# Rebased semaphore counts in a raw multi-engine attention and FFN kernel, with starting credits for output and transpose hand-offs

A Trainium2 kernel in raw Bass, reviewed for correctness before it was run.

## The reference

~~~python
import numpy as np
import jax
import jax.numpy as jnp
def _softmax(x, axis=-1):
    return jax.nn.softmax(x, axis=axis)
def _gelu(x):
    return jax.nn.gelu(x, approximate=True)
def _silu(x):
    return jax.nn.silu(x)
def _sigmoid(x):
    return jax.nn.sigmoid(x)
def _layernorm(x, axis=-1, eps=1e-05):
    m = jnp.mean(x, axis=axis, keepdims=True)
    v = jnp.var(x, axis=axis, keepdims=True)
    return (x - m) / jnp.sqrt(v + eps)
def _scatter_add(tgt, idx, src, axis=0):
    return tgt.at[idx].add(src)
def _segment_sum(src, seg, n):
    return jax.ops.segment_sum(src, seg, n)
kernel_name = 'mk_sandwich_d1_jaxref_r8_3863aa'
def setup_inputs(seed: int=0):
    np.random.seed(seed)
    _w = jnp.asarray
    def _L0_attn_setup():
        import jax, jax.numpy as jnp
        import numpy as np
        D_MODEL = 128
        N_HEADS = 16
        D_HEAD = 64
        BATCH = 4
        SEQ = 256
        NEG = -1000000000.0
        key = jax.random.key(seed)
        k1, k2, k3, k4, k5 = jax.random.split(key, 5)
        x = jax.random.normal(k1, (BATCH, SEQ, D_MODEL), dtype=jnp.float32)
        std = 0.02
        wq = jax.random.normal(k2, (N_HEADS, D_HEAD, D_MODEL), dtype=jnp.float32) * std
        wk = jax.random.normal(k3, (N_HEADS, D_HEAD, D_MODEL), dtype=jnp.float32) * std
        wv = jax.random.normal(k4, (N_HEADS, D_HEAD, D_MODEL), dtype=jnp.float32) * std
        wo = jax.random.normal(k5, (D_MODEL, N_HEADS * D_HEAD), dtype=jnp.float32) * std
        return {'x': x, 'wq': wq, 'wk': wk, 'wv': wv, 'wo': wo}
    _L0_attn_in = _L0_attn_setup()
    def _L0_ffn_setup():
        import jax, jax.numpy as jnp
        import numpy as np
        DIM = 128
        HIDDEN = 384
        SCALE = 1.0 / 127.0
        def _dequant(w_int, dtype):
            return w_int.astype(dtype) * jnp.asarray(SCALE, dtype)
        key = jax.random.key(seed)
        k_x, k_g, k_u, k_d = jax.random.split(key, 4)
        x = jax.random.normal(k_x, (4, 256, DIM), dtype=jnp.float32)
        w_gate = jax.random.randint(k_g, (HIDDEN, DIM), -127, 128, dtype=jnp.int32)
        w_up = jax.random.randint(k_u, (HIDDEN, DIM), -127, 128, dtype=jnp.int32)
        w_down = jax.random.randint(k_d, (DIM, HIDDEN), -127, 128, dtype=jnp.int32)
        return {'x': x, 'w_gate': w_gate, 'w_up': w_up, 'w_down': w_down}
    _L0_ffn_in = _L0_ffn_setup()
    _d = {'L0_attn_x': _L0_attn_in['x'], 'L0_attn_wq': _L0_attn_in['wq'], 'L0_attn_wk': _L0_attn_in['wk'], 'L0_attn_wv': _L0_attn_in['wv'], 'L0_attn_wo': _L0_attn_in['wo'], 'L0_ffn_w_gate': _L0_ffn_in['w_gate'], 'L0_ffn_w_up': _L0_ffn_in['w_up'], 'L0_ffn_w_down': _L0_ffn_in['w_down']}
    _x0 = _d['L0_attn_x']
    _d['L0_attn_x'] = jax.random.normal(jax.random.fold_in(jax.random.key(seed), 1), (4, 1024, 128), dtype=_x0.dtype)
    del _x0
    return _d
def reference(L0_attn_x, L0_attn_wq, L0_attn_wk, L0_attn_wv, L0_attn_wo, L0_ffn_w_gate, L0_ffn_w_up, L0_ffn_w_down):
    def _L0_attn_ref(x, wq, wk, wv, wo):
        import jax, jax.numpy as jnp
        import numpy as np
        D_MODEL = 128
        N_HEADS = 16
        D_HEAD = 64
        BATCH = 4
        SEQ = 256
        NEG = -1000000000.0
        b, s, _ = x.shape
        scale = jnp.sqrt(jnp.asarray(D_HEAD, x.dtype))
        q = jnp.einsum('bsd,hed->bhse', x, wq)
        k = jnp.einsum('bsd,hed->bhse', x, wk)
        v = jnp.einsum('bsd,hed->bhse', x, wv)
        scores = jnp.einsum('bhse,bhte->bhst', q, k) / scale
        causal_mask = jnp.triu(jnp.ones((s, s), dtype=bool), k=1)
        scores = jnp.where(causal_mask, jnp.asarray(NEG, scores.dtype), scores)
        weights = jax.nn.softmax(scores, axis=-1)
        heads = jnp.einsum('bhst,bhte->bhse', weights, v)
        concat = heads.transpose(0, 2, 1, 3).reshape(b, s, N_HEADS * D_HEAD)
        return concat @ wo.T
    def _L0_ffn_ref(x, w_gate, w_up, w_down):
        import jax, jax.numpy as jnp
        import numpy as np
        DIM = 128
        HIDDEN = 384
        SCALE = 1.0 / 127.0
        def _dequant(w_int, dtype):
            return w_int.astype(dtype) * jnp.asarray(SCALE, dtype)
        wg = _dequant(w_gate, x.dtype)
        wu = _dequant(w_up, x.dtype)
        wd = _dequant(w_down, x.dtype)
        gate = jnp.einsum('bsd,hd->bsh', x, wg)
        up = jnp.einsum('bsd,hd->bsh', x, wu)
        h = jax.nn.silu(gate) * up
        return jnp.einsum('bsh,dh->bsd', h, wd)
    x = L0_attn_x
    x = x + _layernorm(_L0_attn_ref(_layernorm(x, axis=-1), L0_attn_wq, L0_attn_wk, L0_attn_wv, L0_attn_wo), axis=-1)
    x = x + _layernorm(_L0_ffn_ref(_layernorm(x, axis=-1), L0_ffn_w_gate, L0_ffn_w_up, L0_ffn_w_down), axis=-1)
    return x
_drawn_inputs = setup_inputs
def setup_inputs(seed=0):
    import zlib
    import numpy as np
    out = dict(_drawn_inputs(seed))
    spreads = {}
    factors = {}
    for name, (base, spread) in spreads.items():
        noise = np.random.default_rng([zlib.crc32(name.encode()), seed]).standard_normal(out[name].shape)
        drawn = base * np.exp(spread * noise) if base else spread * noise
        out[name] = jnp.asarray(drawn.astype(out[name].dtype))
    for name, factor in factors.items():
        out[name] = (out[name] * factor).astype(out[name].dtype)
    return out
~~~

## The kernel before

This version passed the check below.

~~~python
import numpy as np
import concourse.bass as bass
import concourse.mybir as mybir
from concourse.alu_op_type import AluOpType as ALU
from contextlib import ExitStack
F32 = mybir.dt.float32
F16 = mybir.dt.float16
BF16 = mybir.dt.bfloat16
I32 = mybir.dt.int32
ACT = mybir.ActivationFunctionType
AX_X = mybir.AxisListType.X
P = 128
SEQS, SEQ, DIM = 4, 1024, 128
HEADS, HEAD = 16, 64
HID = 384
PAIRS = HEADS // 2
BLOCKS = SEQ // P
CH = 512
HB = HID // P
EPS = 1e-5
W_SCALE = 64.0
Q_EVAC = 1.0 / (W_SCALE * 8)
K_EVAC = 1.0 / W_SCALE
ATT_EPS = EPS * (W_SCALE * W_SCALE) ** 2
FFN_DIV = 127.0
def step_groups(i):
    blocks = [(h, t) for h in range(2) for t in range(i + 1)]
    return [blocks[c:c + 4] for c in range(0, len(blocks), 4)]
STEPS = 2 * BLOCKS
GROUPS = [(s, blk) for s in range(STEPS) for blk in step_groups(s % BLOCKS)]
NG = len(GROUPS)
STEP_GROUPS = [[g for g in range(NG) if GROUPS[g][0] == s] for s in range(STEPS)]
POOL_GROUPS = [g for g in range(NG) if g % 4 == 2]
LAG = 1
BODY_TASKS = [
    ("q", 0, 0), None, ("k", 0, 0), ("v", 0, 0), ("q", 0, 1), ("o", 0, 0), ("k", 0, 1), ("v", 0, 1),
    ("q", 1, 0), ("o", 0, 1), ("k", 1, 0), ("v", 1, 0), ("q", 1, 1), ("o", 1, 0), ("k", 1, 1), ("v", 1, 1),
    ("o", 1, 1),
]
TASK_NO = {t: n for n, t in enumerate([t for t in BODY_TASKS if t])}
BODY_TASK_COUNT = len(TASK_NO)
W_TASKS = 8 + 3
X_TASKS = SEQS * SEQ // CH
FIRST_TASKS = 6
PRE_TASKS = W_TASKS + X_TASKS + FIRST_TASKS
FFN_TASKS = 2
def build(nc, x, wq, wk, wv, wo, wg, wu, wd, out):
    ctx = ExitStack()
    def sb(name, shape, dt):
        return ctx.enter_context(nc.sbuf_tensor(name, shape, dt))
    def pb(name, shape, dt):
        return ctx.enter_context(nc.psum_tensor(name, shape, dt))
    def sem(name):
        return ctx.enter_context(nc.semaphore(name))
    with ctx:
        x_sb = sb("x_sb", [P, SEQS * BLOCKS, DIM], F32)
        xT_hi = sb("xT_hi", [P, SEQS * SEQ], F16)
        xT_lo = sb("xT_lo", [P, SEQS * SEQ], F16)
        f_int = sb("f_int", [P, 3, HB * P], I32)
        wT_hi = sb("wT_hi", [P, 4, PAIRS * P], F16)
        wT_lo = sb("wT_lo", [P, 4, PAIRS * P], F16)
        fT = sb("fT", [P, 3, HB * P], F16)
        ident = sb("ident", [P, P], F32)
        ident_bf = sb("ident_bf", [P, P], BF16)
        causal = sb("causal", [P, P], BF16)
        zeros = sb("zeros", [P, CH], F16)
        minus_half = sb("minus_half", [P, 8], F32)
        q_hi = sb("q_hi", [P, 2, SEQ], F16)
        q_lo = sb("q_lo", [P, 2, SEQ], F16)
        k_hi = sb("k_hi", [P, 2, SEQ], F16)
        k_lo = sb("k_lo", [P, 2, SEQ], F16)
        v_hi = sb("v_hi", [P, 2, SEQ], F16)
        v_lo = sb("v_lo", [P, 2, SEQ], F16)
        probs = sb("probs", [P, 2, 2, SEQ], F32)
        negmax = sb("negmax", [P, 4, 2], F32)
        rowsum = sb("rowsum", [P, 4, 2], F32)
        recip = sb("recip", [P, 4, 2], F32)
        pT_hi = sb("pT_hi", [P, 4, CH], F16)
        pT_lo = sb("pT_lo", [P, 4, CH], F16)
        pT_f = sb("pT_f", [P, 2, CH], F32)
        o_n = sb("o_n", [P, BLOCKS, P], F32)
        stage = sb("stage", [P, 2, CH], F32)
        oT_hi = sb("oT_hi", [P, PAIRS * SEQ], F16)
        oT_lo = sb("oT_lo", [P, PAIRS * SEQ], F16)
        w_raw = oT_hi[:, :].bitcast(F32).rearrange("p (w r d) -> p w r d", w=4, r=PAIRS)
        f_raw = oT_lo[:, 0:2 * 3 * HB * P].bitcast(F32).rearrange("p (w c) -> p w c", w=3)
        bst = sb("bst", [P, 8, 6], F32)
        mv = sb("mv", [P, 8, 2], F32)
        veps = sb("veps", [P, 8], F32)
        rstd = sb("rstd", [P, 8], F32)
        yn = sb("yn", [P, 8, DIM], F32)
        x1 = sb("x1", [P, 8, DIM], F32)
        x1n = sb("x1n", [P, 8, DIM], F32)
        x1T_hi = sb("x1T_hi", [P, SEQ], F16)
        x1T_lo = sb("x1T_lo", [P, SEQ], F16)
        e_f = sb("e_f", [P, 2, CH], F32)
        d_f = sb("d_f", [P, 2, CH], F32)
        r_f = sb("r_f", [P, 2, CH], F32)
        g_f = sb("g_f", [P, 2, CH], F32)
        h_f = sb("h_f", [P, 2, CH], F32)
        h_hi = sb("h_hi", [P, 2, HB, CH], F16)
        h_lo = sb("h_lo", [P, 2, HB, CH], F16)
        res = sb("res", [P, 8, DIM], F32)
        scores = pb("scores", [P, 2, SEQ], F32)
        pT = pb("pT", [P, 2, CH], F32)
        o_ps = pb("o_ps", [P, CH], F32)
        misc = pb("misc", [P, CH], F32)
        dma_w = sem("dma_w")
        dma_f = sem("dma_f")
        dma_x = [sem(f"dma_x{i}") for i in range(4)]
        dma_out = sem("dma_out")
        const_made = sem("const_made")
        const_ready = sem("const_ready")
        f_cast = sem("f_cast")
        ln_x_stats = sem("ln_x_stats")
        ln_x_aggr = sem("ln_x_aggr")
        ln_x_veps = sem("ln_x_veps")
        ln_x_rstd = sem("ln_x_rstd")
        ln_x_done = sem("ln_x_done")
        bank_filled = sem("bank_filled")
        staged = sem("staged")
        hi_split = sem("hi_split")
        split_done = sem("split_done")
        scores_ready = sem("scores_ready")
        max_ready = sem("max_ready")
        probs_ready = sem("probs_ready")
        pT_filled = sem("pT_filled")
        pT_copied = sem("pT_copied")
        lo_by_vector = sem("lo_by_vector")
        lo_by_pool = sem("lo_by_pool")
        pv_done = sem("pv_done")
        recip_ready = sem("recip_ready")
        o_ready = sem("o_ready")
        y_ready = sem("y_ready")
        st1, ag1, ve1, rs1, yn1_done, x1_done = [sem(n) for n in ("st1", "ag1", "ve1", "rs1", "yn1_done", "x1_done")]
        st2, ag2, ve2, rs2, x1n_done = [sem(n) for n in ("st2", "ag2", "ve2", "rs2", "x1n_done")]
        st3, ag3, ve3, rs3, yn3_done, res_done = [sem(n) for n in ("st3", "ag3", "ve3", "rs3", "yn3_done", "res_done")]
        gu_ready, e_ready, d_ready, r_ready, g_ready, h_ready, hh_ready, hl_ready, z_ready = [sem(n) for n in (
            "gu_ready", "e_ready", "d_ready", "r_ready", "g_ready", "h_ready", "hh_ready", "hl_ready", "z_ready")]
        held = sem("held")
        RING = 4
        def task_count(n, seq, t):
            return n * BODY_TASK_COUNT + seq * FFN_TASKS + (PRE_TASKS + t + 1)
        pool_before = [len([q for q in POOL_GROUPS if q < g]) for g in range(NG + 1)]
        vec_before = [g - pool_before[g] for g in range(NG + 1)]
        def hi_count(n, seq, pools, tasks):
            return n * (len(POOL_GROUPS) + BODY_TASK_COUNT) + seq * FFN_TASKS + (PRE_HI + pools + tasks)
        PRE_HI = PRE_TASKS - 3
        def group_lo_ready(eng, n, g, before=0):
            if g < 0:
                g += NG
                if g in POOL_GROUPS:
                    eng.wait_ge(lo_by_pool, n * len(POOL_GROUPS) + (pool_before[g + 1] - len(POOL_GROUPS)) + 2)
                else:
                    eng.wait_ge(lo_by_vector, n * (NG - len(POOL_GROUPS)) + (vec_before[g + 1] - vec_before[NG]) + 2)
            elif g in POOL_GROUPS:
                eng.wait_ge(lo_by_pool, n * len(POOL_GROUPS) + pool_before[g + 1] + 2)
            else:
                eng.wait_ge(lo_by_vector, n * (NG - len(POOL_GROUPS)) + vec_before[g + 1] + 2)
        def hold(eng, semaphore, count):
            eng.wait_ge(semaphore, count)
            eng.sem_inc(held, 1)
        block = ctx.enter_context(nc.Block())
        @block.sync
        def _(sp):
            xv = x.rearrange("b (k p) d -> p (b k) d", p=P)
            for i in range(4):
                sp.dma_start(x_sb[:, i * 8:(i + 1) * 8, :], xv[:, i * 8:(i + 1) * 8, :]).then_inc(dma_x[i], 16)
                if i == 0:
                    for w, src in enumerate((wq, wk, wv)):
                        sp.dma_start(w_raw[:, w, :, :],
                                     src.rearrange("(r a) e d -> (a e) r d", a=2)).then_inc(dma_w, 16)
                    sp.dma_start(w_raw[:, 3, :, :], wo.rearrange("d (r c) -> d r c", c=P)).then_inc(dma_w, 16)
                    sp.dma_start(f_int[:, 0, :].rearrange("p (r d) -> p r d", d=DIM),
                                 wg.rearrange("(r p) d -> p r d", p=P)).then_inc(dma_f, 16)
                    sp.dma_start(f_int[:, 1, :].rearrange("p (r d) -> p r d", d=DIM),
                                 wu.rearrange("(r p) d -> p r d", p=P)).then_inc(dma_f, 16)
                    sp.dma_start(f_int[:, 2, :], wd).then_inc(dma_f, 16)
            with sp.Fori(0, SEQS) as seq:
                sp.wait_ge(res_done, seq * 2 + 2)
                sp.dma_start(out[bass.ds(seq, 1), :, :].rearrange("b (k p) d -> p (b k) d", p=P),
                             res[:, :, :]).then_inc(dma_out, 16)
            sp.wait_ge(dma_out, 16 * SEQS)
        @block.tensor
        def _(pe):
            mm = nc.tensor.matmul
            def task(count, before, fill):
                if before is not None:
                    pe.wait_ge(staged, before)
                fill().then_inc(bank_filled, 1)
            def transposes(srcs):
                def fill():
                    for c, s in enumerate(srcs):
                        last = nc.tensor.transpose(misc[:, c * P:(c + 1) * P], s, ident[:, :])
                    return last
                return fill
            def proj(kind, pair, seq, half):
                col = pair * P
                def fill():
                    if kind != "v":
                        w = "qk".index(kind)
                        rhs = (xT_hi[:, bass.ds(seq * SEQ + half * CH, CH)], xT_lo[:, bass.ds(seq * SEQ + half * CH, CH)])
                        lhs = (wT_hi[:, w, bass.ds(col, P)], wT_lo[:, w, bass.ds(col, P)])
                        mm(misc[:, :], lhs[0], rhs[0], start=True, stop=False)
                        mm(misc[:, :], lhs[0], rhs[1], start=False, stop=False)
                        return mm(misc[:, :], lhs[1], rhs[0], start=False, stop=True)
                    for c in range(4):
                        o = misc[:, c * P:(c + 1) * P]
                        tok = bass.ds(seq * SEQ + half * CH + c * P, P)
                        mm(o, xT_hi[:, tok], wT_hi[:, 2, bass.ds(col, P)], start=True, stop=False)
                        mm(o, xT_hi[:, tok], wT_lo[:, 2, bass.ds(col, P)], start=False, stop=False)
                        last = mm(o, xT_lo[:, tok], wT_hi[:, 2, bass.ds(col, P)], start=False, stop=True)
                    return last
                return fill
            def step_scores(s):
                buf, i = (s // BLOCKS) % 2, s % BLOCKS
                keys = (i + 1) * P
                qs = slice(i * P, (i + 1) * P)
                for c0 in range(0, keys, CH):
                    c1 = min(c0 + CH, keys)
                    last_chunk = c1 == keys
                    for n, (a, b) in enumerate(((q_hi, k_hi), (q_hi, k_lo), (q_lo, k_hi))):
                        for h in range(2):
                            r = slice(h * HEAD, (h + 1) * HEAD)
                            last = mm(scores[:, h, c0:c1], a[r, buf, qs], b[r, buf, c0:c1], start=(n == 0),
                                      stop=(n == 2 and not last_chunk))
                    if last_chunk:
                        for h in range(2):
                            mm(scores[:, h, i * P:keys], ident_bf[:, :], causal[:, :], start=False,
                               stop=True).then_inc(scores_ready, 1)
            done = 0
            pe.wait_ge(const_ready, 1)
            pe.wait_ge(dma_w, 64)
            for w in range(4):
                for half in range(2):
                    task(None, done if done else None, transposes(
                        [w_raw[:, w, half * 4 + c, :] for c in range(4)]))
                    done += 1
            pe.wait_ge(f_cast, 3)
            for f in range(3):
                task(None, done, transposes([f_raw[:, f, c * P:(c + 1) * P] for c in range(HB)]))
                done += 1
            for g in range(X_TASKS):
                pe.wait_ge(ln_x_done, g + 1)
                task(None, done, transposes([x1n[:, (g % 2) * 4 + c, :] for c in range(4)]))
                done += 1
            pe.wait_ge(split_done, W_TASKS + X_TASKS)
            for kind, half in (("q", 0), ("k", 0), ("v", 0), ("q", 1), ("k", 1), ("v", 1)):
                task(None, done, proj(kind, 0, 0, half))
                done += 1
            pe.wait_ge(split_done, PRE_TASKS - 4)
            step_scores(0)
            pe.sem_inc(pv_done, RING)
            pe.sem_inc(lo_by_vector, 2)
            pe.sem_inc(lo_by_pool, 2)
            pe.sem_inc(pT_copied, 2)
            with pe.Fori(0, SEQS) as seq:
                with pe.Fori(0, SEQS) as j:
                    n = pe.snap(seq * 4 + j)
                    task_no = 0
                    def pv(g):
                        s, blocks = GROUPS[g]
                        buf, i = (s // BLOCKS) % 2, s % BLOCKS
                        group_lo_ready(pe, n, g)
                        if g == STEP_GROUPS[s][0]:
                            pe.wait_ge(o_ready, n * STEPS + s)
                        for c, (h, t) in enumerate(blocks):
                            o = o_ps[:, h * HEAD:(h + 1) * HEAD]
                            col = slice(c * P, (c + 1) * P)
                            vs = slice(t * P + h * HEAD, t * P + (h + 1) * HEAD)
                            mm(o, pT_hi[:, g % RING, col], v_hi[:, buf, vs], start=(t == 0), stop=False)
                            mm(o, pT_hi[:, g % RING, col], v_lo[:, buf, vs], start=False, stop=False)
                            last = mm(o, pT_lo[:, g % RING, col], v_hi[:, buf, vs], start=False, stop=(t == i))
                        last.then_inc(pv_done, 1)
                    for s in range(STEPS):
                        u, i = s // BLOCKS, s % BLOCKS
                        nxt = s + 1
                        if nxt % BLOCKS == 0:
                            pe.wait_ge(split_done, task_count(n, seq, TASK_NO[("k", u, 0)]))
                        if nxt % BLOCKS == 4:
                            if u == 0:
                                pe.wait_ge(split_done, task_count(n, seq, -1))
                            else:
                                pe.wait_ge(split_done, task_count(n, seq, TASK_NO[("k", 0, 1)]))
                        pe.wait_ge(probs_ready, n * 2 * STEPS + (2 * s + 2))
                        step_scores(nxt)
                        t = BODY_TASKS[s]
                        if t:
                            kind, uu, half = t
                            if kind == "o":
                                pe.wait_ge(o_ready, n * STEPS + (uu * BLOCKS + half * 4 + 4))
                                fill = transposes([o_n[:, half * 4 + c, :] for c in range(4)])
                            else:
                                gp = n * 2 + (u + 1)
                                fill = proj(kind, gp % PAIRS, (gp // PAIRS) % SEQS, half)
                            task(None, task_count(n, seq, task_no - 1), fill)
                            task_no += 1
                        if i == 0 and s == 0:
                            pe.wait_ge(split_done, task_count(n, seq, -1))
                        if i == 0 and s == BLOCKS:
                            pe.wait_ge(split_done, task_count(n, seq, TASK_NO[("v", 0, 1)]))
                        for g in STEP_GROUPS[s]:
                            if g % BLOCKS >= 0:
                                pe.wait_ge(probs_ready, n * 2 * STEPS + (2 * s + 1 + GROUPS[g][1][-1][0]))
                            prev = g - 2
                            if (prev % NG) in POOL_GROUPS:
                                pe.wait_ge(pT_copied, n * NG + (prev + 1 + 2))
                            else:
                                group_lo_ready(pe, n, prev)
                            for c, (h, t) in enumerate(GROUPS[g][1]):
                                last = nc.tensor.transpose(pT[:, g % 2, c * P:(c + 1) * P],
                                                           probs[:, s % 2, h, t * P:(t + 1) * P], ident[:, :])
                            last.then_inc(pT_filled, 1)
                            if g >= LAG:
                                pv(g - LAG)
                    for g in range(NG - LAG, NG):
                        pv(g)
                    pe.wait_ge(o_ready, n * STEPS + STEPS)
                    task(None, task_count(n, seq, task_no - 1), transposes([o_n[:, 4 + c, :] for c in range(4)]))
                    task_no += 1
                    assert task_no == BODY_TASK_COUNT
                nb = pe.snap(seq * 4 + 4)
                pe.wait_ge(split_done, nb * BODY_TASK_COUNT + seq * FFN_TASKS + PRE_TASKS)
                pe.wait_ge(probs_ready, nb * 2 * STEPS + 2)
                for half in range(2):
                    for c in range(4):
                        tok = half * CH + c * P
                        o = scores[:, 0, half * CH + c * P:half * CH + (c + 1) * P]
                        for r in range(PAIRS):
                            w = slice(r * P, (r + 1) * P)
                            a = slice(r * SEQ + tok, r * SEQ + tok + P)
                            mm(o, oT_hi[:, a], wT_hi[:, 3, w], start=(r == 0), stop=False)
                            mm(o, oT_hi[:, a], wT_lo[:, 3, w], start=False, stop=False)
                            last = mm(o, oT_lo[:, a], wT_hi[:, 3, w], start=False, stop=(r == PAIRS - 1))
                    last.then_inc(y_ready, 1)
                for half in range(2):
                    pe.wait_ge(x1n_done, seq * 2 + half + 1)
                    task(None, nb * BODY_TASK_COUNT + seq * FFN_TASKS + (PRE_TASKS + half),
                         transposes([x1n[:, half * 4 + c, :] for c in range(4)]))
                for c in range(2 * HB):
                    half, hb = c // HB, c % HB
                    bank = 1 - c % 2
                    if hb == 0:
                        pe.wait_ge(split_done, nb * BODY_TASK_COUNT + seq * FFN_TASKS + (PRE_TASKS + half + 1))
                    if c >= 2:
                        pe.wait_ge(h_ready, seq * 2 * HB + c - 1)
                    elif c == 1:
                        pe.wait_ge(yn1_done, seq * 2 + 2)
                    for m in range(2):
                        o = scores[:, bank, m * CH:(m + 1) * CH]
                        w = fT[:, m, hb * P:(hb + 1) * P]
                        mm(o, w, x1T_hi[:, half * CH:(half + 1) * CH], start=True, stop=False)
                        last = mm(o, w, x1T_lo[:, half * CH:(half + 1) * CH], start=False, stop=True)
                    last.then_inc(gu_ready, 1)
                for half in range(2):
                    pe.wait_ge(hl_ready, seq * 2 * HB + (half + 1) * HB)
                    for c in range(4):
                        o = pT[:, half, c * P:(c + 1) * P]
                        col = slice(c * P, (c + 1) * P)
                        for hb in range(HB):
                            w = fT[:, 2, hb * P:(hb + 1) * P]
                            mm(o, h_hi[:, half, hb, col], w, start=(hb == 0), stop=False)
                            last = mm(o, h_lo[:, half, hb, col], w, start=False, stop=(hb == HB - 1))
                    last.then_inc(z_ready, 1)
                pe.wait_ge(yn3_done, seq * 2 + 2)
        @block.scalar
        def _(act):
            def copy_task(count_filled, slot, cols, scale, free):
                act.wait_ge(bank_filled, count_filled)
                if free is not None:
                    act.wait_ge(split_done, free)
                nc.scalar.activation(stage[:, slot, 0:cols], misc[:, 0:cols], ACT.Copy, scale=scale).then_inc(staged, 1)
            def task_copy(n, seq, t, kind):
                scale = {"q": Q_EVAC, "k": K_EVAC, "v": 1.0, "o": 1.0}[kind]
                copy_task(task_count(n, seq, t), (PRE_TASKS + t) % 2, CH, scale, task_count(n, seq, t - 2))
            def exp(n, s, first=False):
                def head(h):
                    i = s % BLOCKS
                    keys = (i + 1) * P
                    if first:
                        act.wait_ge(max_ready, h + 1)
                    else:
                        act.wait_ge(max_ready, n * 2 * STEPS + (2 * s + h + 1))
                        if h == 0:
                            act.wait_ge(pT_filled, n * NG + (STEP_GROUPS[s - 2][-1] + 1 if s >= 2 else 0))
                    nc.scalar.activation(probs[:, s % 2, h, 0:keys], scores[:, h, 0:keys], ACT.Exp,
                                         bias=negmax[:, s % 4, h:h + 1],
                                         accum_out=rowsum[:, s % 4, h:h + 1]).then_inc(probs_ready, 1)
                return head
            done = 0
            for w in range(4):
                for half in range(2):
                    copy_task(done + 1, done % 2, CH, W_SCALE, done - 1 if done >= 2 else None)
                    done += 1
            for f in range(3):
                copy_task(done + 1, done % 2, HB * P, 1.0, done - 1)
                done += 1
            for g in range(X_TASKS):
                copy_task(done + 1, done % 2, CH, 1.0, done - 1)
                done += 1
            for kind, half in (("q", 0), ("k", 0), ("v", 0), ("q", 1), ("k", 1), ("v", 1)):
                scale = {"q": Q_EVAC, "k": K_EVAC, "v": 1.0}[kind]
                copy_task(done + 1, done % 2, CH, scale, done - 1)
                done += 1
            first = exp(None, 0, first=True)
            first(0)
            first(1)
            with act.Fori(0, SEQS) as seq:
                with act.Fori(0, SEQS) as j:
                    n = act.snap(seq * 4 + j)
                    task_no = 0
                    def group_copy(g):
                        cols = len(GROUPS[g][1]) * P
                        act.wait_ge(pT_filled, n * NG + (g + 1))
                        if g in POOL_GROUPS:
                            k = pool_before[g]
                            act.wait_ge(lo_by_pool, n * len(POOL_GROUPS) + (k + 1))
                            nc.scalar.copy(pT_f[:, k % 2, 0:cols], pT[:, g % 2, 0:cols]).then_inc(pT_copied, 1)
                        else:
                            act.wait_ge(pv_done, n * NG + (g + 1))
                            nc.scalar.copy(pT_hi[:, g % RING, 0:cols], pT[:, g % 2, 0:cols]).then_inc(pT_copied, 1)
                    for s in range(STEPS):
                        nxt = exp(n, s + 1)
                        gs = STEP_GROUPS[s]
                        group_copy(gs[0])
                        nxt(0)
                        for g in gs[1:3]:
                            group_copy(g)
                        nxt(1)
                        for g in gs[3:]:
                            group_copy(g)
                        if BODY_TASKS[s]:
                            task_copy(n, seq, task_no, BODY_TASKS[s][0])
                            task_no += 1
                    task_copy(n, seq, task_no, "o")
                    task_no += 1
                nb = act.snap(seq * 4 + 4)
                for half in range(2):
                    t = nb * BODY_TASK_COUNT + seq * FFN_TASKS + (PRE_TASKS + half)
                    copy_task(t + 1, (PRE_TASKS + half) % 2, CH, 1.0, t - 1)
                for c in range(2 * HB):
                    act.wait_ge(gu_ready, seq * 2 * HB + c + 1)
                    if c >= 2:
                        act.wait_ge(d_ready, seq * 2 * HB + c - 1)
                    nc.scalar.activation(e_f[:, c % 2, :], scores[:, 1 - c % 2, 0:CH], ACT.Exp,
                                         scale=-1.0 / FFN_DIV).then_inc(e_ready, 1)
        @block.vector
        def _(dve):
            tt, ts = nc.vector.tensor_tensor, nc.vector.tensor_scalar
            def row_max(n, s):
                def head(h):
                    keys = (s % BLOCKS + 1) * P
                    if n is None:
                        dve.wait_ge(scores_ready, h + 1)
                    else:
                        dve.wait_ge(scores_ready, n * 2 * STEPS + (2 * s + h + 1))
                    nc.vector.tensor_reduce(negmax[:, s % 4, h:h + 1], scores[:, h, 0:keys], AX_X, ALU.max,
                                            negate=True).then_inc(max_ready, 1)
                return head
            for g in range(X_TASKS):
                if g % 2 == 0:
                    dve.wait_ge(dma_x[g // 2], 16)
                for c in range(4):
                    last = nc.vector.bn_stats(bst[:, (g % 2) * 4 + c, :], x_sb[:, g * 4 + c, :])
                last.then_inc(ln_x_stats, 1)
                dve.wait_ge(ln_x_stats, g + 1)
                if g >= 2:
                    dve.wait_ge(ln_x_rstd, g - 1)
                for c in range(4):
                    last = nc.vector.bn_aggr(mv[:, (g % 2) * 4 + c, :], bst[:, (g % 2) * 4 + c, :])
                last.then_inc(ln_x_aggr, 1)
                dve.wait_ge(ln_x_rstd, g + 1)
                dve.wait_ge(ln_x_aggr, g + 1)
                if g >= 2:
                    dve.wait_ge(bank_filled, W_TASKS + g - 1)
                for c in range(4):
                    k = (g % 2) * 4 + c
                    last = ts(x1n[:, k, :], x_sb[:, g * 4 + c, :], mv[:, k, 0:1], rstd[:, k:k + 1],
                              ALU.subtract, ALU.mult)
                last.then_inc(ln_x_done, 1)
            row_max(None, 0)(0)
            row_max(None, 0)(1)
            with dve.Fori(0, SEQS) as seq:
                with dve.Fori(0, SEQS) as j:
                    n = dve.snap(seq * 4 + j)
                    def group_lo(g):
                        if g in POOL_GROUPS:
                            return
                        cols = len(GROUPS[g][1]) * P
                        dve.wait_ge(pT_copied, n * NG + (g + 1 + 2))
                        tt(pT_lo[:, g % RING, 0:cols], pT[:, g % 2, 0:cols], pT_hi[:, g % RING, 0:cols],
                           ALU.subtract).then_inc(lo_by_vector, 1)
                    def reciprocal(s):
                        dve.wait_ge(probs_ready, n * 2 * STEPS + (2 * s + 2))
                        nc.vector.reciprocal(recip[:, s % 4, :], rowsum[:, s % 4, :]).then_inc(recip_ready, 1)
                    def normalise(s):
                        dve.wait_ge(recip_ready, n * STEPS + (s + 1))
                        dve.wait_ge(pv_done, n * NG + (STEP_GROUPS[s][-1] + 1 + RING))
                        if s % 4 == 0:
                            u, half = s // BLOCKS, (s % BLOCKS) // 4
                            before = (0, half) if u == 1 else None
                            if before:
                                dve.wait_ge(bank_filled, task_count(n, seq, TASK_NO[("o",) + before]))
                            else:
                                dve.wait_ge(bank_filled, task_count(n, seq, -1))
                        tt(o_n[:, s % BLOCKS, :].rearrange("p (h e) -> p h e", h=2),
                           o_ps[:, 0:P].rearrange("p (h e) -> p h e", h=2),
                           recip[:, s % 4, :].unsqueeze(2).to_broadcast([P, 2, HEAD]), ALU.mult).then_inc(o_ready, 1)
                    for s in range(STEPS):
                        nxt = row_max(n, s + 1)
                        gs = STEP_GROUPS[s]
                        nxt(0)
                        if s:
                            reciprocal(s - 1)
                        group_lo(gs[0])
                        if s:
                            normalise(s - 1)
                        nxt(1)
                        for g in gs[1:]:
                            group_lo(g)
                    reciprocal(STEPS - 1)
                    normalise(STEPS - 1)
                def layernorm_stats(count, stats, aggr, k0, src, free=None):
                    for c in range(4):
                        last = nc.vector.bn_stats(bst[:, k0 + c, :], src(c))
                    last.then_inc(stats, 1)
                    hold(dve, stats, count)
                    for c in range(4):
                        last = nc.vector.bn_aggr(mv[:, k0 + c, :], bst[:, k0 + c, :])
                    last.then_inc(aggr, 1)
                def apply_norm(done, dst, k0, src):
                    for c in range(4):
                        k = k0 + c
                        last = ts(dst[:, k, :], src(c), mv[:, k, 0:1], rstd[:, k:k + 1], ALU.subtract, ALU.mult)
                    last.then_inc(done, 1)
                def y_block(half):
                    return lambda c: scores[:, 0, half * CH + c * P:half * CH + (c + 1) * P]
                for half in range(2):
                    dve.wait_ge(y_ready, seq * 2 + half + 1)
                    layernorm_stats(seq * 2 + half + 1, st1, ag1, half * 4, y_block(half))
                for half in range(2):
                    dve.wait_ge(rs1, seq * 2 + half + 1)
                    dve.wait_ge(ag1, seq * 2 + half + 1)
                    apply_norm(yn1_done, yn, half * 4, y_block(half))
                for half in range(2):
                    dve.wait_ge(x1_done, seq * 2 + half + 1)
                    layernorm_stats(seq * 2 + half + 1, st2, ag2, half * 4, lambda c: x1[:, half * 4 + c, :])
                for half in range(2):
                    dve.wait_ge(rs2, seq * 2 + half + 1)
                    dve.wait_ge(ag2, seq * 2 + half + 1)
                    apply_norm(x1n_done, x1n, half * 4, lambda c: x1[:, half * 4 + c, :])
                for c in range(2 * HB):
                    k = seq * 2 * HB + c + 1
                    bank = 1 - c % 2
                    dve.wait_ge(e_ready, k)
                    nc.vector.tensor_scalar_add(d_f[:, c % 2, :], e_f[:, c % 2, :], 1.0).then_inc(d_ready, 1)
                    dve.wait_ge(d_ready, k)
                    nc.vector.reciprocal(r_f[:, c % 2, :], d_f[:, c % 2, :]).then_inc(r_ready, 1)
                    dve.wait_ge(r_ready, k)
                    tt(g_f[:, c % 2, :], scores[:, bank, 0:CH], r_f[:, c % 2, :], ALU.mult).then_inc(g_ready, 1)
                    dve.wait_ge(g_ready, k)
                    if c >= 2:
                        dve.wait_ge(hl_ready, k - 2)
                    nc.vector.scalar_tensor_tensor(out=h_f[:, c % 2, :], in0=scores[:, bank, CH:2 * CH],
                                                   scalar=1.0 / (FFN_DIV * FFN_DIV), in1=g_f[:, c % 2, :],
                                                   op0=ALU.mult, op1=ALU.mult).then_inc(h_ready, 1)
                def z_block(half):
                    return lambda c: pT[:, half, c * P:(c + 1) * P]
                for half in range(2):
                    dve.wait_ge(z_ready, seq * 2 + half + 1)
                    layernorm_stats(seq * 2 + half + 1, st3, ag3, half * 4, z_block(half))
                for half in range(2):
                    dve.wait_ge(rs3, seq * 2 + half + 1)
                    dve.wait_ge(ag3, seq * 2 + half + 1)
                    apply_norm(yn3_done, yn, half * 4, z_block(half))
        @block.gpsimd
        def _(pool):
            gp = nc.gpsimd
            hi_done = [0]
            gp.memset(ident[:, :], 0.0)
            gp.memset(ident_bf[:, :], 0.0)
            gp.memset(causal[:, :], 0.0)
            gp.memset(zeros[:, :], 0.0)
            gp.memset(minus_half[:, :], -0.5).then_inc(const_made, 1)
            pool.wait_ge(const_made, 1)
            for m in (ident, ident_bf):
                gp.affine_select(out=m[:, :], in_=m[:, :], compare_op=ALU.not_equal, fill=1.0, base=0,
                                 pattern=[[-1, P]], channel_multiplier=1)
            gp.affine_select(out=causal[:, :], in_=causal[:, :], compare_op=ALU.is_ge, fill=-1e30, base=0,
                             pattern=[[-1, P]], channel_multiplier=1).then_inc(const_ready, 1)
            pool.wait_ge(dma_f, 48)
            for f in range(3):
                gp.tensor_copy(f_raw[:, f, :], f_int[:, f, :]).then_inc(f_cast, 1)
            def split(src, hi, lo, hi_count, moving=False):
                pool.sem_inc(held, 1)
                if moving:
                    gp.tensor_tensor(hi, src, zeros[:, :], ALU.add).then_inc(hi_split, 1)
                else:
                    gp.tensor_scalar(hi, src, 1.0, 0.0, ALU.mult, ALU.add).then_inc(hi_split, 1)
                pool.wait_ge(hi_split, hi_count)
                return gp.tensor_tensor(lo, src, hi, ALU.subtract)
            def make_rstd(count, aggr, veps_sem, rs_sem, k0, eps):
                hold(pool, aggr, count)
                gp.tensor_scalar(veps[:, k0:k0 + 4], mv[:, k0:k0 + 4, 1], eps, None, ALU.add).then_inc(veps_sem, 1)
                pool.wait_ge(veps_sem, count)
                gp.tensor_tensor(rstd[:, k0:k0 + 4], veps[:, k0:k0 + 4], minus_half[:, 0:4],
                                 ALU.pow).then_inc(rs_sem, 1)
            done = 0
            for w in range(4):
                for half in range(2):
                    pool.wait_ge(staged, done + 1)
                    dst = slice(half * CH, (half + 1) * CH)
                    split(stage[:, done % 2, :], wT_hi[:, w, dst], wT_lo[:, w, dst], done + 1).then_inc(split_done, 1)
                    done += 1
            hi_done = done
            for f in range(3):
                pool.wait_ge(staged, done + 1)
                gp.tensor_scalar(fT[:, f, :], stage[:, done % 2, 0:HB * P], 1.0, 0.0, ALU.mult,
                                 ALU.add).then_inc(split_done, 1)
                done += 1
            for g in range(X_TASKS + 1):
                if g < X_TASKS:
                    make_rstd(g + 1, ln_x_aggr, ln_x_veps, ln_x_rstd, (g % 2) * 4, EPS)
                if g >= 1:
                    pool.wait_ge(staged, done + 1)
                    dst = slice((g - 1) * CH, g * CH)
                    hi_done += 1
                    split(stage[:, done % 2, :], xT_hi[:, dst], xT_lo[:, dst], hi_done).then_inc(split_done, 1)
                    done += 1
            for kind, half in (("q", 0), ("k", 0), ("v", 0), ("q", 1), ("k", 1), ("v", 1)):
                pool.wait_ge(staged, done + 1)
                hi, lo = {"q": (q_hi, q_lo), "k": (k_hi, k_lo), "v": (v_hi, v_lo)}[kind]
                dst = slice(half * CH, (half + 1) * CH)
                hi_done += 1
                split(stage[:, done % 2, :], hi[:, 0, dst], lo[:, 0, dst], hi_done).then_inc(split_done, 1)
                done += 1
            assert done == PRE_TASKS and hi_done == PRE_HI
            with pool.Fori(0, SEQS) as seq:
                with pool.Fori(0, SEQS) as j:
                    n = pool.snap(seq * 4 + j)
                    task_no = 0
                    pools = 0
                    def split_task(t, pools):
                        kind, uu, half = [b for b in BODY_TASKS if b][t]
                        pool.wait_ge(staged, task_count(n, seq, t))
                        src = stage[:, (PRE_TASKS + t) % 2, :]
                        if kind == "o":
                            if uu == 0:
                                pool.wait_ge(y_ready, seq * 2)
                            dst = bass.ds(j * 2 * SEQ + (uu * SEQ + half * CH), CH)
                            hi, lo = oT_hi[:, dst], oT_lo[:, dst]
                        else:
                            a, b = {"q": (q_hi, q_lo), "k": (k_hi, k_lo), "v": (v_hi, v_lo)}[kind]
                            dst = slice(half * CH, (half + 1) * CH)
                            hi, lo = a[:, 1 - uu, dst], b[:, 1 - uu, dst]
                            if half == 0:
                                if kind == "v":
                                    pool.wait_ge(pv_done, n * NG + (NG // 2 * uu + RING))
                                else:
                                    pool.wait_ge(scores_ready, n * 2 * STEPS + (2 * BLOCKS * uu))
                        split(src, hi, lo, hi_count(n, seq, pools, t + 1), kind == "o").then_inc(split_done, 1)
                    for s in range(STEPS):
                        for g in STEP_GROUPS[s]:
                            if g in POOL_GROUPS:
                                cols = len(GROUPS[g][1]) * P
                                pool.wait_ge(pT_copied, n * NG + (g + 1 + 2))
                                pool.wait_ge(pv_done, n * NG + (g + 1))
                                pools += 1
                                split(pT_f[:, (pools - 1) % 2, 0:cols], pT_hi[:, g % RING, 0:cols],
                                      pT_lo[:, g % RING, 0:cols],
                                      hi_count(n, seq, pools, task_no)).then_inc(lo_by_pool, 1)
                        if BODY_TASKS[s]:
                            split_task(task_no, pools)
                            task_no += 1
                    split_task(task_no, pools)
                    task_no += 1
                nb = pool.snap(seq * 4 + 4)
                for half in range(2):
                    make_rstd(seq * 2 + half + 1, ag1, ve1, rs1, half * 4, ATT_EPS)
                for half in range(2):
                    pool.wait_ge(yn1_done, seq * 2 + half + 1)
                    gp.tensor_tensor(x1[:, half * 4:half * 4 + 4, :],
                                     x_sb[:, bass.ds(seq * 8 + half * 4, 4), :],
                                     yn[:, half * 4:half * 4 + 4, :], ALU.add).then_inc(x1_done, 1)
                for half in range(2):
                    make_rstd(seq * 2 + half + 1, ag2, ve2, rs2, half * 4, EPS)
                for half in range(2):
                    pool.wait_ge(staged, nb * BODY_TASK_COUNT + seq * FFN_TASKS + (PRE_TASKS + half + 1))
                    dst = slice(half * CH, (half + 1) * CH)
                    split(stage[:, (PRE_TASKS + half) % 2, :], x1T_hi[:, dst], x1T_lo[:, dst],
                          hi_count(nb, seq, 0, half + 1)).then_inc(split_done, 1)
                for c in range(2 * HB):
                    half, hb = c // HB, c % HB
                    k = seq * 2 * HB + c + 1
                    hold(pool, h_ready, k)
                    gp.tensor_scalar(h_hi[:, half, hb, :], h_f[:, c % 2, :], 1.0, 0.0, ALU.mult,
                                     ALU.add).then_inc(hh_ready, 1)
                    pool.wait_ge(hh_ready, k)
                    gp.tensor_tensor(h_lo[:, half, hb, :], h_f[:, c % 2, :], h_hi[:, half, hb, :],
                                     ALU.subtract).then_inc(hl_ready, 1)
                for half in range(2):
                    make_rstd(seq * 2 + half + 1, ag3, ve3, rs3, half * 4, EPS * FFN_DIV * FFN_DIV)
                for half in range(2):
                    pool.wait_ge(yn3_done, seq * 2 + half + 1)
                    pool.wait_ge(dma_out, seq * 16)
                    gp.tensor_tensor(res[:, half * 4:half * 4 + 4, :], x1[:, half * 4:half * 4 + 4, :],
                                     yn[:, half * 4:half * 4 + 4, :], ALU.add).then_inc(res_done, 1)
_INS = ["L0_attn_x", "L0_attn_wq", "L0_attn_wk", "L0_attn_wv", "L0_attn_wo",
        "L0_ffn_w_gate", "L0_ffn_w_up", "L0_ffn_w_down"]
def kernel(**inputs):
    import concourse.bacc as _bacc
    from concourse.bass_utils import run_bass_kernel_spmd as _run
    nc = _bacc.Bacc("TRN2", target_bir_lowering=False, num_devices=1)
    arrays, args = {}, []
    for name in _INS:
        a = np.ascontiguousarray(inputs[name])
        arrays[f"in_{name}"] = a
        args.append(nc.dram_tensor(f"in_{name}", a.shape, mybir.dt.from_np(a.dtype), kind="ExternalInput").ap())
    out = nc.dram_tensor("out_0", (SEQS, SEQ, DIM), F32, kind="ExternalOutput").ap()
    build(nc, *args, out)
    r = _run(nc, [arrays], core_ids=[0])
    return r.results[0]["out_0"]
~~~

## The change

The kernel runs a causal attention layer and a gated FFN on five engines synchronised by hand-written semaphores. This revision removes the loop waits whose threshold was zero on the first trip. `dma_out`, `o_ready`, `pT_filled` and `y_ready` each receive a starting credit before the main loops, and every wait on them is raised by the same amount. The `scores_ready` wait is raised by one and uses the count that the first score step has already produced.

~~~diff
--- before.py
+++ after.py
@@ -163,8 +163,9 @@
         block = ctx.enter_context(nc.Block())
         @block.sync
         def _(sp):
             xv = x.rearrange("b (k p) d -> p (b k) d", p=P)
+            sp.sem_inc(dma_out, 16)
             for i in range(4):
                 sp.dma_start(x_sb[:, i * 8:(i + 1) * 8, :], xv[:, i * 8:(i + 1) * 8, :]).then_inc(dma_x[i], 16)
                 if i == 0:
                     for w, src in enumerate((wq, wk, wv)):
@@ -179,9 +180,9 @@
             with sp.Fori(0, SEQS) as seq:
                 sp.wait_ge(res_done, seq * 2 + 2)
                 sp.dma_start(out[bass.ds(seq, 1), :, :].rearrange("b (k p) d -> p (b k) d", p=P),
                              res[:, :, :]).then_inc(dma_out, 16)
-            sp.wait_ge(dma_out, 16 * SEQS)
+            sp.wait_ge(dma_out, 16 * (SEQS + 1))
         @block.tensor
         def _(pe):
             mm = nc.tensor.matmul
             def task(count, before, fill):
@@ -253,8 +254,11 @@
             pe.sem_inc(pv_done, RING)
             pe.sem_inc(lo_by_vector, 2)
             pe.sem_inc(lo_by_pool, 2)
             pe.sem_inc(pT_copied, 2)
+            pe.sem_inc(o_ready, 1)
+            pe.sem_inc(pT_filled, 1)
+            pe.sem_inc(y_ready, 1)
             with pe.Fori(0, SEQS) as seq:
                 with pe.Fori(0, SEQS) as j:
                     n = pe.snap(seq * 4 + j)
                     task_no = 0
@@ -262,9 +266,9 @@
                         s, blocks = GROUPS[g]
                         buf, i = (s // BLOCKS) % 2, s % BLOCKS
                         group_lo_ready(pe, n, g)
                         if g == STEP_GROUPS[s][0]:
-                            pe.wait_ge(o_ready, n * STEPS + s)
+                            pe.wait_ge(o_ready, n * STEPS + (s + 1))
                         for c, (h, t) in enumerate(blocks):
                             o = o_ps[:, h * HEAD:(h + 1) * HEAD]
                             col = slice(c * P, (c + 1) * P)
                             vs = slice(t * P + h * HEAD, t * P + (h + 1) * HEAD)
@@ -287,9 +291,9 @@
                         t = BODY_TASKS[s]
                         if t:
                             kind, uu, half = t
                             if kind == "o":
-                                pe.wait_ge(o_ready, n * STEPS + (uu * BLOCKS + half * 4 + 4))
+                                pe.wait_ge(o_ready, n * STEPS + (uu * BLOCKS + half * 4 + 4 + 1))
                                 fill = transposes([o_n[:, half * 4 + c, :] for c in range(4)])
                             else:
                                 gp = n * 2 + (u + 1)
                                 fill = proj(kind, gp % PAIRS, (gp // PAIRS) % SEQS, half)
@@ -314,9 +318,9 @@
                             if g >= LAG:
                                 pv(g - LAG)
                     for g in range(NG - LAG, NG):
                         pv(g)
-                    pe.wait_ge(o_ready, n * STEPS + STEPS)
+                    pe.wait_ge(o_ready, n * STEPS + (STEPS + 1))
                     task(None, task_count(n, seq, task_no - 1), transposes([o_n[:, 4 + c, :] for c in range(4)]))
                     task_no += 1
                     assert task_no == BODY_TASK_COUNT
                 nb = pe.snap(seq * 4 + 4)
@@ -381,9 +385,9 @@
                         act.wait_ge(max_ready, h + 1)
                     else:
                         act.wait_ge(max_ready, n * 2 * STEPS + (2 * s + h + 1))
                         if h == 0:
-                            act.wait_ge(pT_filled, n * NG + (STEP_GROUPS[s - 2][-1] + 1 if s >= 2 else 0))
+                            act.wait_ge(pT_filled, n * NG + (STEP_GROUPS[s - 2][-1] + 1 + 1 if s >= 2 else 1))
                     nc.scalar.activation(probs[:, s % 2, h, 0:keys], scores[:, h, 0:keys], ACT.Exp,
                                          bias=negmax[:, s % 4, h:h + 1],
                                          accum_out=rowsum[:, s % 4, h:h + 1]).then_inc(probs_ready, 1)
                 return head
@@ -410,9 +414,9 @@
                     n = act.snap(seq * 4 + j)
                     task_no = 0
                     def group_copy(g):
                         cols = len(GROUPS[g][1]) * P
-                        act.wait_ge(pT_filled, n * NG + (g + 1))
+                        act.wait_ge(pT_filled, n * NG + (g + 1 + 1))
                         if g in POOL_GROUPS:
                             k = pool_before[g]
                             act.wait_ge(lo_by_pool, n * len(POOL_GROUPS) + (k + 1))
                             nc.scalar.copy(pT_f[:, k % 2, 0:cols], pT[:, g % 2, 0:cols]).then_inc(pT_copied, 1)
@@ -535,9 +539,9 @@
                     last.then_inc(done, 1)
                 def y_block(half):
                     return lambda c: scores[:, 0, half * CH + c * P:half * CH + (c + 1) * P]
                 for half in range(2):
-                    dve.wait_ge(y_ready, seq * 2 + half + 1)
+                    dve.wait_ge(y_ready, seq * 2 + (half + 1 + 1))
                     layernorm_stats(seq * 2 + half + 1, st1, ag1, half * 4, y_block(half))
                 for half in range(2):
                     dve.wait_ge(rs1, seq * 2 + half + 1)
                     dve.wait_ge(ag1, seq * 2 + half + 1)
@@ -645,9 +649,9 @@
                         pool.wait_ge(staged, task_count(n, seq, t))
                         src = stage[:, (PRE_TASKS + t) % 2, :]
                         if kind == "o":
                             if uu == 0:
-                                pool.wait_ge(y_ready, seq * 2)
+                                pool.wait_ge(y_ready, seq * 2 + 1)
                             dst = bass.ds(j * 2 * SEQ + (uu * SEQ + half * CH), CH)
                             hi, lo = oT_hi[:, dst], oT_lo[:, dst]
                         else:
                             a, b = {"q": (q_hi, q_lo), "k": (k_hi, k_lo), "v": (v_hi, v_lo)}[kind]
@@ -656,9 +660,9 @@
                             if half == 0:
                                 if kind == "v":
                                     pool.wait_ge(pv_done, n * NG + (NG // 2 * uu + RING))
                                 else:
-                                    pool.wait_ge(scores_ready, n * 2 * STEPS + (2 * BLOCKS * uu))
+                                    pool.wait_ge(scores_ready, n * 2 * STEPS + (2 * BLOCKS * uu + 1))
                         split(src, hi, lo, hi_count(n, seq, pools, t + 1), kind == "o").then_inc(split_done, 1)
                     for s in range(STEPS):
                         for g in STEP_GROUPS[s]:
                             if g in POOL_GROUPS:
@@ -701,9 +705,9 @@
                 for half in range(2):
                     make_rstd(seq * 2 + half + 1, ag3, ve3, rs3, half * 4, EPS * FFN_DIV * FFN_DIV)
                 for half in range(2):
                     pool.wait_ge(yn3_done, seq * 2 + half + 1)
-                    pool.wait_ge(dma_out, seq * 16)
+                    pool.wait_ge(dma_out, seq * 16 + 16)
                     gp.tensor_tensor(res[:, half * 4:half * 4 + 4, :], x1[:, half * 4:half * 4 + 4, :],
                                      yn[:, half * 4:half * 4 + 4, :], ALU.add).then_inc(res_done, 1)
 _INS = ["L0_attn_x", "L0_attn_wq", "L0_attn_wk", "L0_attn_wv", "L0_attn_wo",
         "L0_ffn_w_gate", "L0_ffn_w_up", "L0_ffn_w_down"]
~~~

## The check

The check is the build for the chip, then a run in the instruction-level simulator with its race detector on. The run must end, and the outputs must be finite and agree with the reference within bounds. The ways it can end:

A. it passes
B. a data race: two accesses to the same memory (SBUF, PSUM or DRAM) that nothing orders, a PSUM bank conflict among them
C. a semaphore race: a wait that different increments can meet, or an increment or clear that is not ordered with a wait and can change what the wait sees
D. deadlock or hang: instructions wait on each other for ever, whether the build finds the cycle, the simulator stops, or the run times out
E. NaN or inf turns up in an output or on the way
F. wrong values: finite, but they differ from the reference by more than the check allows
G. a read of memory that was never written or still holds another tile's data, or an access out of bounds
H. the build refuses the kernel: no space, an operand or instruction that the hardware rules do not allow, or a check of the builder such as low-precision accumulation
I. the chip stops the program with an error

## The review, before the run

The change touches only semaphore counts, so the risks are a wait that was not rebased, a threshold that is never reached, or a credit that meets a wait meant for real work.

**`dma_out`.** `sp.sem_inc(dma_out, 16)` plus four output DMAs gives 80, and the last wait is `16 * (SEQS + 1)` = 80. Pool waits for `seq * 16 + 16`.
- On trip 0 it waits for 16. Only the credit can meet this, because the first output DMA needs `res_done` >= 2, and that is produced after this wait.
- On trip 1 it waits for 32, the credit plus DMA 0, so `res` is not overwritten while it is being stored. DMA k+1 waits on `res_done`, which follows Pool's wait for DMA k, so two output DMAs never share the count in flight.

**`o_ready`.** PE adds 1, and DVE adds 1 per `normalise`. All three waits are on PE and are rebased: `(s + 1)`, `(... + 4 + 1)` and `(STEPS + 1)`.
- At n=0, s=0 the wait for 1 is met by PE's own credit.
- DVE's first increment needs `pv_done` >= 0+1+4 = 5, which means the credit `RING` plus `pv(0)`. It therefore cannot stand in for the credit.
- At step s the threshold still means that s earlier normalisations are done, which protects `o_ps`.

**`pT_filled`.** PE adds 1, then 1 per group. There are two waits, both on ACT.
- `group_copy` uses `g + 1 + 1`.
- In `exp`, the expression `STEP_GROUPS[s - 2][-1] + 1 + 1 if s >= 2 else 1` parses as (…+2) or 1. For s=1 it gives n*NG+1, which means all groups of earlier trips are transposed. This protects `probs[:, 1]` as before.

The exp before the loop does not use this semaphore.

**`y_ready`.** PE adds 1, then 2 per sequence. DVE waits for `seq * 2 + (half + 1 + 1)`, which matches 1 + 2·seq + half + 1. Pool waits for `seq * 2 + 1`, so the previous sequence's output projection has finished reading `oT_hi/oT_lo`. On sequence 0 the credit meets it.

**`scores_ready`.** This one is raised without a credit, so it is the likeliest place for a hang.
- `step_scores(0)` gives 2 before the loop, and each step adds 2.
- For uu=0 the threshold is 32n+1, the first head of step 16n. PE issues that step before the loop or at s=15 of the trip before.
- For uu=1 the threshold is 32n+17, the first head of step 8, issued at s=7.
- Pool has already waited on `staged` for the same q or k task. PE fills that task only after `step_scores(1)` or `step_scores(9)`, so the higher count is already implied.
- It is stricter than the old wait and still covers the last reads of the q/k buffer being replaced.

**Placement of the credits.** The PE credits follow the existing `pe.sem_inc(pT_copied, 2)`, before the loops. No wait in the preamble of another engine depends on them, so no cycle appears. PE already mixed sequencer increments with its own matmul increments on `pv_done`, and a PE credit with another engine's increments on `lo_by_vector`, `lo_by_pool` and `pT_copied`.

**Unchanged.** Buffers, banks, shapes, dtypes, numerics and the semaphore count are untouched. The new wait values are affine in the same loop variables and remain small.

**Least trusted place.** `sp.sem_inc(dma_out, 16)` puts an engine increment on a DMA semaphore. The Trainium skill's DMA page advises dedicating a semaphore to DMA, zero at first DMA use, and waiting for multiples of 16. The multiples hold here. The zero start does not, so a strict tool could object. SP program order places the credit before every output DMA, so the count itself is unambiguous.

Chances: A 87%, B 2%, C 4%, D 3%, E 0.5%, F 1%, G 0.5%, H 1.5%, I 0.5%.

Forecast: A.

## The result

The version passed the check.

## Which parts matter

Each of these was run through the same check:

- the change without its part at lines 257 to 266 (from `with pe.Fori(0, SEQS) as seq:`) of the kernel before: deadlocked ("DeadlockException: Deadlock detected! / simulate(): machine quiescent with 22 timeline(s) still parked — deadlock: /   core 0 I-2143: parked on SemWait { wait: SyncWait { sync_type: semaphore, id: 122, ant_name: Some("pT_filled"), wait_mode: sem_ge_reg, wait_value: None, wait_reg: Some("Activation_tmp_2139") }, receive_overhead_ns: 4 }")
- the change without its part at lines 291 to 318 (from `pe.wait_ge(o_ready, n * STEPS + (uu * BLOCKS + half * 4 + 4))`) of the kernel before: failed with a data race ("RaceCondition: Single-core race (core 0) / WRITE(o_n) without proper synchronization with prior op READ(o_n) which is PE instruction #957, but this WRITE is only synchronized with PE instructions through #953. / Prior Instruction I-1716 :  PE Matmult out=[dt.float32@misc_set+384:[[512, 128], [1, 128]]] in=[dt.float32@ident_set:[[128, 128], [1, 128]], dt.float32@o_n_set+896:[[1024, 128], [1, 128]]] start_tensor_calc=True stop_tensor_calc=True is_transpose=True tile_size=(128, 128) tile_position=(0, 0)  update:S[bank_filled]++1")
- the change without its part at lines 385 to 414 (from `act.wait_ge(pT_filled, n * NG + (STEP_GROUPS[s - 2][-1] + 1 if s >= 2 `) of the kernel before: read memory that it had not written, or went out of bounds ("RuntimeError: Attempt to read data for psum tensor pT (id: 2) accessed memory that's uninitialized")

## Why

The version passes because each credit added before the loops is matched by every wait on that semaphore, and the one wait raised without a credit asks for a count that is already implied. Runs with parts left out decide this for `pT_filled` and for part of `o_ready`.

**`pT_filled`.** PE adds 1 before the loops and 1 per group. ACT waits with `n * NG + (g + 1 + 1)`, so group 0 of the first trip needs 2, the credit plus its own transposes.
- With the old ACT waits kept, group 0 needs only 1, which the credit meets. ACT can then read `pT` before PE has written it. That run stopped with "psum tensor pT (id: 2) accessed memory that's uninitialized".
- With the PE credits and the rebased `pv` wait left out together, ACT still wants 2. In ACT's code, `group_copy(gs[0])` stands before `nxt(0)`. In PE's code, group 0's transposes bring the count to 1, and the next step then waits for `probs_ready` 4 before it goes on. The exps that would supply this come after ACT's parked copy. ACT waits for PE and PE for ACT, and the tool names `pT_filled` with an Activation register.
- Over 16 trips of NG = 40 groups the count reaches 641. The last group's threshold is 600 + 41 = 641.

**`o_ready`.** PE adds 1 and each `normalise` adds 1. The tail wait `n * STEPS + (STEPS + 1)` means that all 16 normalisations of the trip are done before the last `o_n` transposes.
- With the "o" task wait and the tail wait both left at their old values, the tail wait is met by the credit and 15 normalisations. The pv wait of step 15 already guarantees that many, so nothing covers the sixteenth.
- The race fits this place. The prior read is at `o_n_set+896`, which is block 7, and it writes `misc_set+384`, which is c = 3. DVE's last `normalise` waits on `pv_done` of the trip's final group. The four transposes follow that group's matmuls, which matches a write synchronised through #953 against a read at #957.
- By the code, the "o" wait for `(0, 1)` at s = 9 is backed by `probs_ready`. DVE issues `normalise(7)` before `nxt(1)`, whose maximum feeds the exp that PE has already waited for. That this wait alone is redundant was not run.

**`y_ready`.** PE's credit and eight increments make 9. DVE's last wait is 3·2 + 3 = 9. Pool's `seq * 2 + 1` means that the previous sequence's projection has read `oT`. Leaving out the credits stopped on `pT_filled` first, so no run isolates this semaphore.

**`dma_out`.** The SP credit and four stores make 80, and the last wait is `16 * (SEQS + 1)` = 80. Pool's `seq * 16 + 16` holds back writes to `res` until the previous store has landed. Without the credit, Pool would wait for 16 before producing `res_done`, and SP would wait for `res_done` before the first store. With the credit but the old Pool wait, `res` could be rewritten during a store. Neither was run.

**`scores_ready`.** The new thresholds are 32n+1 and 32n+17. Pool has already waited on `staged` for a task that PE fills after `step_scores(1)` or `step_scores(9)` of that trip, so those counts are passed. No run isolates this line.

The evidence also does not show whether the raised waits are needed at all compared with the old zero thresholds, since the version before passed too.

## On a chip

The Trainium skill's page "DMA: Bandwidth & Descriptors" says a DMA semaphore must be 0 at first DMA use, while `sp.sem_inc(dma_out, 16)` makes it 16. The simulator accepted this, and nothing shown runs it on a chip. By the code, SP issues the credit before any store and two stores are never counted in flight together, so the count is unambiguous if a non-zero start is allowed.

## The review in hindsight

The forecast was right. The deciding step was to take each credited semaphore in turn and list all its waits with numbers: `group_copy` uses `g + 1 + 1`, the conditional in `exp` parses as (…+2) or 1, and all three `o_ready` waits are rebased. The runs with parts left out show that old ACT waits give an uninitialised read, that the old "o" and tail waits together give a race, and that leaving out the PE credits together with the rebased `pv` wait gives a deadlock.

The `scores_ready` argument was sound too: Pool's earlier wait on `staged` implies the higher count, so this wait, raised without a credit, does not hang.

The review listed the tail wait `(STEPS + 1)` only as rebased. It did not say that this is where no other wait covers the last `normalise`, so that one count short becomes a race on `o_n`. It also put least trust in `dma_out`, for which no ablation was run.

## What to carry to other kernels

When a semaphore gets a starting credit, list every wait on it on every engine and rebase each one. A DMA semaphore needs more care, because the skill's DMA page asks for zero at first DMA use and no run here shows a credited one on a chip. The runs here show both directions: raised waits without the credit deadlocked, and a credit with old waits gave an uninitialised read or a race. Look hardest at the wait after a loop's last step, where no later wait may cover the final item. For a wait raised without a credit, check that the producer reaches the higher count without needing anything that comes after the wait; here an earlier wait already implied that count.
